# A change to a kernel

A Trainium2 kernel in raw Bass. Each change is traced through the code before it is run; then its result is given, and at the end why.

## The inputs

From the reference program:

~~~python
kernel_name = 'mk_seq_preln_d1_jaxref_r8_ea6a46'
_drawn_inputs = setup_inputs
def setup_inputs(seed: int=0):
    np.random.seed(seed)
    _w = jnp.asarray
    def _L0_attn_setup():
        import jax, jax.numpy as jnp
        import numpy as np
        NQ, NKV, HD, SW = (32, 8, 64, 64)
        QM = NQ // NKV
        def _rope_tables(L):
            inv_freq = (1.0 / 1024.0) ** jnp.linspace(0.0, 1.0, HD // 4)
            inv_freq = jnp.concatenate([inv_freq, jnp.zeros(HD // 4)])
            theta = jnp.arange(L, dtype=jnp.float32)[:, None] * inv_freq[None, :]
            return (jnp.cos(theta), jnp.sin(theta))
        def _apply_rope(x, cos, sin):
            x1, x2 = jnp.split(x, 2, axis=-1)
            return jnp.concatenate([x1 * cos + x2 * sin, -x1 * sin + x2 * cos], axis=-1)
        key = jax.random.key(seed)
        k1, k2, k3 = jax.random.split(key, 3)
        B, L, D = (1, 256, 256)
        x = jax.random.normal(k1, (B, L, D), jnp.float32)
        W_qkv = jax.random.normal(k2, (D, (NQ + 2 * NKV) * HD), jnp.float32) * 0.02
        W_out = jax.random.normal(k3, (NQ * HD, D), jnp.float32) * 0.02
        s = jnp.zeros((1, NKV, QM), jnp.float32)
        return {'x': x, 'W_qkv': W_qkv, 'W_out': W_out, 's': s}
    _L0_attn_in = _L0_attn_setup()
    def _L0_ffn_setup():
        import math
        import jax, jax.numpy as jnp
        import numpy as np
        NUM_EXPERTS = 8
        TOP_K = 2
        CAP_FACTOR = 1.25
        D_MODEL = 256
        D_HIDDEN = 1024
        B, S = (4, 256)
        key = jax.random.key(seed)
        ks = jax.random.split(key, 6)
        x = jax.random.normal(ks[0], (B, S, D_MODEL), dtype=jnp.float32)
        gating_w = jax.random.normal(ks[1], (D_MODEL, NUM_EXPERTS), dtype=jnp.float32) * (1.0 / math.sqrt(D_MODEL))
        w1 = jax.random.normal(ks[2], (NUM_EXPERTS, D_MODEL, D_HIDDEN), dtype=jnp.float32) * (1.0 / math.sqrt(D_MODEL))
        b1 = jnp.zeros((NUM_EXPERTS, D_HIDDEN), dtype=jnp.float32)
        w2 = jax.random.normal(ks[3], (NUM_EXPERTS, D_HIDDEN, D_MODEL), dtype=jnp.float32) * (1.0 / math.sqrt(D_HIDDEN))
        b2 = jnp.zeros((NUM_EXPERTS, D_MODEL), dtype=jnp.float32)
        return {'x': x, 'gating_w': gating_w, 'w1': w1, 'b1': b1, 'w2': w2, 'b2': b2}
    _L0_ffn_in = _L0_ffn_setup()
    _d = {'L0_attn_x': _L0_attn_in['x'], 'L0_attn_W_qkv': _L0_attn_in['W_qkv'], 'L0_attn_W_out': _L0_attn_in['W_out'], 'L0_attn_s': _L0_attn_in['s'], 'L0_ffn_gating_w': _L0_ffn_in['gating_w'], 'L0_ffn_w1': _L0_ffn_in['w1'], 'L0_ffn_b1': _L0_ffn_in['b1'], 'L0_ffn_w2': _L0_ffn_in['w2'], 'L0_ffn_b2': _L0_ffn_in['b2']}
    _x0 = _d['L0_attn_x']
    _d['L0_attn_x'] = jax.random.normal(jax.random.fold_in(jax.random.key(seed), 1), (4, 512, 256), dtype=_x0.dtype)
    del _x0
    return _d
def setup_inputs(seed=0):
    import zlib
    import numpy as np
    out = dict(_drawn_inputs(seed))
    spreads = {'L0_attn_s': (0.0, 0.1), 'L0_ffn_b1': (0.0, 0.1), 'L0_ffn_b2': (0.0, 0.1)}
    factors = {}
    for name, (base, spread) in spreads.items():
        noise = np.random.default_rng([zlib.crc32(name.encode()), seed]).standard_normal(out[name].shape)
        drawn = base * np.exp(spread * noise) if base else spread * noise
        out[name] = jnp.asarray(drawn.astype(out[name].dtype))
    for name, factor in factors.items():
        out[name] = (out[name] * factor).astype(out[name].dtype)
    return out
~~~

## The kernel

This version passes the check below. Parts that the changes do not touch are left out, as marked.

~~~python
from contextlib import ExitStack
import concourse.bass as bass
from concourse import mybir
from concourse.alu_op_type import AluOpType as ALU
F32 = mybir.dt.float32
F32R = mybir.dt.float32r
U32 = mybir.dt.uint32
ACT = mybir.ActivationFunctionType
AX = mybir.AxisListType.X
P = 128
B, L, D = 4, 512, 256
T = B * L
TILES = T // P
TPB = L // P
KC = D // P
NKV, QM, HD = 8, 4, 64
NQ = NKV * QM
GROUPS = B * NKV
BAND = 64
GW = QM * HD + 2 * HD
RH = HD // 4
PAIRS = QM // 2
UNITS = QM * TPB
E, HID, CAP, TOPK = 8, 1024, 640, 2
HC = HID // P
SLOTT = CAP // P
HALF = CAP // 2
EPS = 1e-5
SCALE = HD ** -0.5
MASKED = -3.0e38
NOWHERE = 1.0e6
LAG = 4
RING = 8
def moe_layer(nc, x, w_qkv, w_out, sink, gate_w, w1, b1, w2, b2, rope, out):
    ctx = ExitStack()
    with ctx:
        slot_rows = nc.dram_tensor("slot_rows", (E * CAP, D), F32, kind="Internal").ap()
        x_parts = nc.dram_tensor("x_parts", (B, P, 2 * KC * L), F32, kind="Internal").ap()
        expert_rows = nc.dram_tensor("expert_rows", (E * CAP, D), F32, kind="Internal").ap()
        def sem(name):
            return ctx.enter_context(nc.semaphore(name))
        def sb(name, shape, dt=F32, c=ctx):
            return c.enter_context(nc.sbuf_tensor(name, shape, dt))
        banks = [ctx.enter_context(nc.psum_tensor(f"bank{i}", [P, 512], F32)) for i in range(8)]
        FFN2 = banks[3:8]
        SCORE, TURN = banks[0:2], banks[2:4]
        OUT, PROJ, QTURN, KTURN = banks[4], banks[5], banks[6], banks[7]
        LN_TILES = TILES - TPB
# ... lines 49 to 60 left out
        before = sb("before", [P, P])
# ... lines 62 to 77 left out
        valid = sb("valid", [P, TPB, TOPK])
        slot_f = sb("slot_f", [P, TPB, TOPK])
        skip_f = sb("skip_f", [P, TPB, TOPK])
        scatter_idx = sb("scatter_idx", [P, TPB * TOPK], U32)
        gather_idx = sb("gather_idx", [P, TILES * TOPK], U32)
        item_w = sb("item_w", [P, TILES * TOPK])
        s_const = sem("s_const")
        s_x_in = [sem(f"s_x_in{b}") for b in range(B)]
        s_w0_in = sem("s_w0_in")
        s_wo_in = sem("s_wo_in")
        s_sink_in = sem("s_sink_in")
        s_weights_in = sem("s_weights_in")
        s_small_in = sem("s_small_in")
        s_gate_in = sem("s_gate_in")
        s_bias_in = sem("s_bias_in")
        s_rows_gone = sem("s_rows_gone")
        s_dve = sem("s_dve")
        s_pool = sem("s_pool")
        s_hi = sem("s_hi")
        s_pool2 = sem("s_pool2")
        s_ln = sem("s_ln")
        s_sink = sem("s_sink")
        s_denom = sem("s_denom")
        s_place = sem("s_place")
        s_route = sem("s_route")
# ... lines 103 to 108 left out
        s_norm_turned = sem("s_norm_turned")
        s_xT_hi = sem("s_xT_hi")
        s_xT_lo = sem("s_xT_lo")
        s_parts_out = sem("s_parts_out")
        s_wq_hi = sem("s_wq_hi")
        s_wq_lo = sem("s_wq_lo")
        s_xcur = sem("s_xcur")
        s_batch = sem("s_batch")
        s_proj = sem("s_proj")
        s_proj_out = sem("s_proj_out")
# ... lines 119 to 170 left out
        actx = ExitStack()
        w_qkv_hi = sb("w_qkv_hi", [P, KC, NKV, GW], F32R, c=actx)
        w_qkv_lo = sb("w_qkv_lo", [P, KC, NKV, GW], F32R, c=actx)
        wo_sb = sb("wo_sb", [P, NQ // 2, D], c=actx)
        xcur = sb("xcur", [P, 2, KC, L], F32R, c=actx)
        MASK_W = 2 * L - P
# ... lines 177 to 189 left out
        v_sb = [sb(f"v_sb{i}", [P, TPB, HD], c=actx) for i in range(2)]
        probs_ring = sb("probs_ring", [P, RING, L], c=actx)
        probs = [probs_ring[:, i, :] for i in range(RING)]
        probs_t = [sb(f"probs_t{h}", [P, TPB, L], c=actx) for h in range(QM)]
        neg_max = [sb(f"neg_max{i}", [P, UNITS], c=actx) for i in range(2)]
        sums = [sb(f"sums{i}", [P, UNITS], c=actx) for i in range(2)]
        sink_arg = sb("sink_arg", [P, UNITS], c=actx)
        sink_exp = sb("sink_exp", [P, UNITS], c=actx)
        denom = sb("denom", [P, UNITS], c=actx)
        recip = sb("recip", [P, UNITS], c=actx)
        recip_cols = sb("recip_cols", [P, TPB, 2, HD], c=actx)
        recip_sb = sb("recip_sb", [P, L], c=actx)
        heads_sb = sb("heads_sb", [P, PAIRS, L], c=actx)
        heads = [heads_sb[:, p, :] for p in range(PAIRS)]
        actx.close()
        mctx = ExitStack()
        w1_raw = sb("w1_raw", [P, KC, HID], c=mctx)
        w2_raw = sb("w2_raw", [P, HC, D], c=mctx)
        b1_rows = sb("b1_rows", [E * HC, P], c=mctx)
        b1_sb = sb("b1_sb", [P, E, HC], c=mctx)
        b1_cur = sb("b1_cur", [P, HC], c=mctx)
        b2_sb = sb("b2_sb", [P, E, D], c=mctx)
        w1_hi = sb("w1_hi", [P, KC, HID], F32R, c=mctx)
        w1_lo = sb("w1_lo", [P, KC, HID], F32R, c=mctx)
        w2_hi = sb("w2_hi", [P, HC, D], F32R, c=mctx)
        w2_lo = sb("w2_lo", [P, HC, D], F32R, c=mctx)
        slots = sb("slots", [P, SLOTT, D], c=mctx)
        slots_hi = sb("slots_hi", [P, KC * CAP], F32R, c=mctx)
        slots_lo = sb("slots_lo", [P, KC * CAP], F32R, c=mctx)
        hidden = [sb(f"hidden{i}", [P, CAP], c=mctx) for i in range(2)]
        hidden_hi = sb("hidden_hi", [P, HC, CAP], F32R, c=mctx)
        hidden_lo = sb("hidden_lo", [P, HC, CAP], F32R, c=mctx)
        expert_sb = sb("expert_sb", [P, SLOTT, D], c=mctx)
        gathered = [sb(f"gathered{i}", [P, TPB * TOPK, D], c=mctx) for i in range(2)]
        combined = [sb(f"combined{i}", [P, TPB, D], c=mctx) for i in range(2)]
        mctx.close()
        AHEAD = {
            "pe": [s_pv, s_y],
            "pool": [s_rows_gone],
            "dve": [s_heads, s_residual],
        }
        def start_ahead(eng, name):
            for s in AHEAD[name]:
                eng.sem_inc(s, 1)
        def later(n):
            return not isinstance(n, int) or n > 0
        def plain(eng):
            eng.sem_inc(s_passed, 1)
        x_rows = x.rearrange("b (t p) d -> p (b t) d", p=P)
        out_rows = out.rearrange("b (t p) d -> p (b t) d", p=P)
        PROJ_AT = {-15: 0, -13: 1, -11: 2, -7: 3}
        QK_AT = {-11: 0, -8: 1, -5: 2, -2: 3}
        PV_AT = {13 + 9 * p + c: (p, c) for p in range(PAIRS) for c in range(TPB)}
        SINK_AT = {8: 0, 16: 1}
        RECIP_AT = {10: 0, 17: 1}
        WIDEN_AT = {13: 0, 19: 1}
        HEADS_AT = {17: 0, 26: 1}
        Y_AT = {27: 0, 29: 1}
        def period(step, g, j, prev=True, cur=True, nxt=True, also=None, b=None):
            for n in range(UNITS):
                if cur:
                    step(n, g, j, int(nxt), b)
                if prev:
                    step(n + UNITS, g - 1, 1 - j, int(cur) + int(nxt), None)
                if nxt:
                    step(n - UNITS, g + 1, 1 - j, 2, b)
                if also:
                    also(n)
        ROUTE_FROM = -4
        def all_periods(eng, step, route):
            def route_first(b):
                return lambda n: route(n - UNITS, b, False) if n - UNITS >= ROUTE_FROM else None
            period(step, 0, 0, prev=False)
            period(step, 1, 1)
            with eng.Fori(0, B - 1) as b:
                with eng.Fori(0, NKV // 2 - 1) as i:
                    for k in range(2):
                        period(step, b * NKV + i * 2 + (k + 2), k)
                period(step, b * NKV + NKV, 0, also=route_first(b))
                period(step, b * NKV + (NKV + 1), 1, also=lambda n: route(n, b, False), b=b)
            with eng.Fori(0, NKV // 2 - 2) as i:
                for k in range(2):
                    period(step, i * 2 + (GROUPS - NKV + 2 + k), k)
            period(step, GROUPS - 2, 0)
            period(step, GROUPS - 1, 1, nxt=False)
# ... lines 275 to 277 left out
        def xT_part(n, part):
            b, t = divmod(n, TPB)
            if b == 0:
                return xcur[:, part, :, t * P:(t + 1) * P]
            return probs_t[b][:, part * KC:(part + 1) * KC, t * P:(t + 1) * P].bitcast(F32R)
        NORM_BANKS = banks[0:4]
        WQ_RAW = [(first, buf.rearrange("p h q -> p (h q)")[:, 0:KC * n * GW]
                   .rearrange("p (c s n) -> p c s n", c=KC, n=GW), n)
                  for first, buf, n in [(0, heads_sb[:, :, :], 1), (1, probs_ring[:, :, :], 5), (6, probs_t[0][:, :, :], 2)]]
        def wq_raw(a, b):
            for first, view, n in WQ_RAW:
                if first <= a and b <= first + n:
                    return view[:, :, a - first:b - first, :]
        block = ctx.enter_context(nc.Block())
        @block.sync
        def _(sp):
            sp.dma_start(x_sb[:, 0:TPB, :], x_rows[:, 0:TPB, :]).then_inc(s_x_in[0], 16)
            QW, KW = NQ * HD, NKV * HD
            parts = [(0, QM * HD, 0), (QM * HD, HD, QW), (QM * HD + HD, HD, QW + KW)]
            def load_wq(first, n, done):
                for kc in range(KC):
                    rows = w_qkv[kc * P:(kc + 1) * P, :]
                    for at, width, col in parts:
                        a = col + first * width
                        sp.dma_start(wq_raw(first, first + n)[:, kc, :, at:at + width],
                                     rows[:, a:a + n * width].rearrange("p (g n) -> p g n", n=width)).then_inc(done, 16)
            load_wq(0, 1, s_w0_in)
            sp.dma_start(rope_sb[:, :, :, :], rope).then_inc(s_small_in, 16)
            sp.wait_ge(s_w0_in, 16 * 3 * KC)
            for b in range(1, B):
                sp.dma_start(x_sb[:, b * TPB:(b + 1) * TPB, :],
                             x_rows[:, b * TPB:(b + 1) * TPB, :]).then_inc(s_x_in[b], 16)
            load_wq(1, 5, s_weights_in)
            load_wq(6, 2, s_weights_in)
            sp.dma_start(sink_all[:, :], sink.rearrange("a k m -> a (k m)").partition_broadcast(P)
                         .rearrange("p a n -> p (a n)")).then_inc(s_sink_in, 16)
            sp.dma_start(wo_sb[:, :, :], w_out.rearrange("(c p) n -> p c n", p=P)).then_inc(s_wo_in, 16)
            sp.dma_start(gate_sb[:, :, :], gate_w.rearrange("(c p) e -> p c e", p=P)).then_inc(s_gate_in, 16)
            sp.wait_ge(s_const, 3)
            sp.dma_start(slot_rows.rearrange("(p j) d -> p j d", p=P),
                         x2T[:, 0:KC, :].rearrange("p c d -> p (c d)").unsqueeze(1)
                         .broadcast_to([P, E * CAP // P, D])).then_inc(s_zero_rows, 16)
            sp.wait_ge(s_xT_lo, TPB)
            sp.sem_inc(s_batch, 1)
            for b in range(1, B):
                sp.wait_ge(s_xT_hi, (b + 1) * TPB)
                sp.wait_ge(s_xT_lo, (b + 1) * TPB)
                sp.dma_start(x_parts[b], probs_t[b][:, :, :].rearrange("p c q -> p (c q)")).then_inc(s_parts_out, 16)
            sp.wait_ge(s_proj, GROUPS * TPB)
            sp.dma_start(w1_raw[:, :, :], w1[0].rearrange("(c p) n -> p c n", p=P)).then_inc(s_w1_in, 16)
            sp.dma_start(w2_raw[:, :, :], w2[0].rearrange("(c p) n -> p c n", p=P)).then_inc(s_w2_in, 16)
            sp.wait_ge(s_residual, 2 * GROUPS + 1)
            sp.dma_start(b1_rows[:, :], b1.rearrange("e (c p) -> (e c) p", p=P)).then_inc(s_bias_in, 16)
            sp.dma_start(b2_sb[:, :, :].rearrange("p e d -> p (e d)"),
                         b2.rearrange("(a e) d -> a (e d)", a=1).partition_broadcast(P)
                         .rearrange("p a n -> p (a n)")).then_inc(s_bias_in, 16)
            sp.wait_ge(s_scattered, 16 * TILES * TOPK)
            def slots_in(e):
                sp.dma_start(slots[:, :, :], slot_rows[bass.ds(e * CAP, CAP), :]
                             .rearrange("(p j) d -> p j d", j=SLOTT)).then_inc(s_slots_in, 16)
            def rows_out(e):
                sp.wait_ge(s_expert_sb, SLOTT * e + SLOTT)
                sp.dma_start(expert_rows[bass.ds(e * CAP, CAP), :].rearrange("(p j) d -> p j d", j=SLOTT),
                             expert_sb[:, :, :]).then_inc(s_expert_out, 16)
# ... lines 342 to 363 left out
        def _(pool):
            start_ahead(pool, "pool")
            steps = [0]
            def own(ins):
                steps[0] += 1
                ins.then_inc(s_pool, 1)
                pool.wait_ge(s_pool, steps[0])
# ... lines 371 to 383 left out
            ROT_STEPS = 4
            def split(g, t):
# ... lines 386 to 390 left out
                NH = QM + 1
# ... lines 392 to 417 left out
            def keep_v(g, j):
                if later(2 * g - 2):
                    pool.wait_ge(s_pv, 2 * g - 2 + 1)
                plain(pool)
                nc.gpsimd.tensor_copy(v_sb[j][:, :, :], v_next[:, :, :]).then_inc(s_v, 1)
            pool.wait_ge(s_small_in, 16)
            def group(g, j, routed=None):
                for t in range(TPB):
                    split(g, t)
                    if routed is not None:
                        scatter(routed, t)
                keep_v(g, j)
            def scatter(b, t):
                if t == 0:
                    pool.wait_ge(s_routed, b + 1)
                plain(pool)
                for k in range(TOPK):
                    c = t * TOPK + k
                    nc.gpsimd.indirect_dma_start(
                        slot_rows, bass.IndirectOffsetOnAxis(ap=scatter_idx[:, c:c + 1], axis=0),
                        xn2[:, t, :], None, bounds_check=E * CAP - 1, oob_is_err=False).then_inc(s_scattered, 16)
# ... lines 439 to 446 left out
            for g in range(1, 4):
                group(g, g % 2)
            pool.wait_ge(s_parts_out, 16 * (B - 1))
            pool.wait_ge(s_zero_rows, 16)
            with pool.Fori(0, B - 1) as b:
                with pool.Fori(0, NKV // 2 - 2) as i:
                    for j in range(2):
                        group(b * NKV + i * 2 + (j + 4), j)
                pool.wait_ge(s_proj, b * (NKV * TPB) + NKV * TPB)
                plain(pool)
                nc.gpsimd.dma_start(xcur[:, :, :, :].rearrange("p a c q -> p (a c q)"),
                                    x_parts[bass.ds(b + 1, 1)].rearrange("a p n -> p (a n)")).then_inc(s_xcur, 16)
                pool.wait_ge(s_xcur, b * 16 + 16)
                pool.sem_inc(s_batch, 1)
                for j in range(3):
                    group(b * NKV + (NKV + j), j % 2)
                group(b * NKV + (NKV + 3), 1, routed=b)
                pool.wait_ge(s_scattered, b * (16 * TPB * TOPK) + 16 * TPB * TOPK)
                pool.sem_inc(s_rows_gone, 1)
            with pool.Fori(0, NKV // 2 - 2) as i:
                for j in range(2):
                    group(i * 2 + (GROUPS - NKV + 4 + j), j)
            for t in range(TPB):
                scatter(B - 1, t)
# ... lines 471 to 487 left out
        def _(act):
            def root(n):
                act.wait_ge(s_var, n + 1)
                nc.scalar.activation(std[:, 0:(TPB, LN_TILES)[n]], var_eps[:, 0:(TPB, LN_TILES)[n]],
                                     ACT.Sqrt).then_inc(s_std, 1)
            def norm_hi(n):
                act.wait_ge(s_norm_turned, n + 1)
                nc.scalar.activation(xT_part(n, 0), NORM_BANKS[n % 4][:, 0:D].rearrange("p (c q) -> p c q", c=KC),
                                     ACT.Copy).then_inc(s_xT_hi, 1)
            def wq_hi(a, b):
                nc.scalar.activation(w_qkv_hi[:, :, a:b, :], wq_raw(a, b), ACT.Copy).then_inc(s_wq_hi, 1)
            def proj_out(g, t):
                q = g * TPB + t
                act.wait_ge(s_proj, q + 1)
                if later(q - 1):
                    act.wait_ge(s_split, q - 1)
                if t == 0 and later(g):
                    act.wait_ge(s_v, g)
                nc.scalar.activation(qk_sb[t % 2][:, :], PROJ[:, 0:GW - HD], ACT.Copy)
                nc.scalar.activation(v_next[:, t, :], PROJ[:, GW - HD:GW], ACT.Copy).then_inc(s_proj_out, 1)
            def k_out(g, j, t):
                act.wait_ge(s_qk_turned, g * TPB + t + 1)
                nc.scalar.activation(k_st[j][:, :, t * P:(t + 1) * P],
                                     KTURN[:, 0:2 * P].rearrange("p (s q) -> p s q", s=2),
                                     ACT.Copy).then_inc(s_k_ready, 1)
            def act_step(n, g, j, follow, routed):
                if n in PROJ_AT:
                    proj_out(g, PROJ_AT[n])
                if n in QK_AT:
                    k_out(g, j, QK_AT[n])
                if n - 1 in WIDEN_AT:
                    p = WIDEN_AT[n - 1]
# ... lines 520 to 522 left out
                    nc.scalar.activation(recip_sb[:, :], QTURN[:, :], ACT.Copy).then_inc(s_recip_sb, 1)
                if 0 <= n < UNITS:
                    act.wait_ge(s_neg_max, g * UNITS + n + 1)
                    nc.scalar.activation(probs[n % RING][:, :], probs[n % RING][:, :], ACT.Exp,
                                         bias=neg_max[j][:, n:n + 1], scale=-1.0,
                                         accum_out=sums[j][:, n:n + 1]).then_inc(s_probs, 1)
                u = n - LAG
                if 0 <= u < UNITS and u % 2 == 1:
                    h, t = divmod(u, TPB)
                    act.wait_ge(s_turned, g * UNITS + u + 1)
                    if later(2 * g - 1 + h // 2):
                        act.wait_ge(s_pv, 2 * g - 1 + h // 2 + 1)
                    nc.scalar.activation(probs_t[h][:, :, t * P:(t + 1) * P],
                                         TURN[1][:, :].rearrange("p (c q) -> p c q", c=TPB),
                                         ACT.Copy).then_inc(s_probs_t[1], 1)
                if n in SINK_AT:
                    p = SINK_AT[n]
                    act.wait_ge(s_sink_arg, 2 * g + p + 1)
                    nc.scalar.activation(sink_exp[:, 8 * p:8 * p + 8], sink_arg[:, 8 * p:8 * p + 8],
                                         ACT.Exp).then_inc(s_sink_exp, 1)
            act.wait_ge(s_w0_in, 16 * 3 * KC)
            wq_hi(0, 1)
            root(0)
            for n in range(TPB):
                norm_hi(n)
            for t in range(2):
                proj_out(0, t)
            act.wait_ge(s_weights_in, 16 * 6 * KC)
            wq_hi(1, 2)
            root(1)
            wq_hi(2, 6)
            proj_out(0, 2)
            for n in range(TPB, 2 * TPB):
                norm_hi(n)
            k_out(0, 0, 0)
            for n in range(2 * TPB, 3 * TPB):
                norm_hi(n)
            proj_out(0, 3)
            k_out(0, 0, 1)
            for n in range(3 * TPB, 4 * TPB):
                norm_hi(n)
            wq_hi(6, 8)
            k_out(0, 0, 2)
            k_out(0, 0, 3)
            act.wait_ge(s_parts_out, 16 * (B - 1))
            def act_route(r, b, last):
                if r == 0:
                    act.wait_ge(s_var, b + 3)
                    nc.scalar.activation(std[:, 0:TPB], var_eps[:, 0:TPB], ACT.Sqrt).then_inc(s_std, 1)
                if r == 3:
                    act.wait_ge(s_zero_rows, 16)
                if r in (3, 4):
                    half = r - 3
                    act.wait_ge(s_norm2_turned, b * 2 + half + 1)
                    nc.scalar.activation(x2T[:, half * 4:half * 4 + 4, :],
                                         KTURN[:, :].rearrange("p (c q) -> p c q", c=4),
                                         ACT.Copy).then_inc(s_x2T, 1)
                if r == 7:
                    act.wait_ge(s_shifted, b + 1)
                    nc.scalar.activation(gates[:, :, :], gates[:, :, :], ACT.Exp).then_inc(s_gate_exp, 1)
# ... lines 583 to 588 left out
            def w1_split(e):
                act.wait_ge(s_w1_in, e * 16 + 16)
                if later(e):
                    act.wait_ge(s_hidden, e * HC)
                nc.scalar.activation(w1_hi[:, :, :], w1_raw[:, :, :], ACT.Copy).then_inc(s_w1_hi, 1)
                if later(e):
                    act.wait_ge(s_relu, e * HC)
                nc.scalar.activation(b1_cur[:, :], b1_sb[:, bass.ds(e, 1), :].rearrange("p a c -> p (a c)"),
                                     ACT.Copy).then_inc(s_b1, 1)
            def w2_split(e):
                act.wait_ge(s_w2_in, e * 16 + 16)
                if later(e):
                    act.wait_ge(s_expert, e * SLOTT)
                nc.scalar.activation(w2_hi[:, :, :], w2_raw[:, :, :], ACT.Copy).then_inc(s_w2_hi, 1)
            def slots_split(e):
                for c in range(3):
                    act.wait_ge(s_slots_turned, e * 3 + (c + 1))
                    n0, n1 = c * 512, min(KC * CAP, c * 512 + 512)
                    nc.scalar.activation(slots_hi[:, n0:n1], banks[c][:, 0:n1 - n0],
                                         ACT.Copy).then_inc(s_slots_hi, 1)
            def relus(e, with_w2):
                act.wait_ge(s_b1, e + 2)
                for c in range(HC):
# ... lines 612 to 619 left out
                    ins.then_inc(s_relu, 1)
                    if c == 1 and with_w2:
                        w2_split(e)
            w1_split(0)
# ... lines 624 to 631 left out
        def _(dve):
            start_ahead(dve, "dve")
            LN_STEPS = [0, 2 * TPB + 5, 2 * TPB + 5 + 2 * LN_TILES + 5]
# ... lines 635 to 655 left out
            def normalise(n, t):
                if n >= TPB:
                    dve.wait_ge(s_norm_turned, n - TPB + 1)
                nc.vector.tensor_scalar(xn2[:, n % TPB, :], x_sb[:, n, :], mean_var[:, t, 0:1],
                                        rstd[:, t:t + 1], ALU.subtract, ALU.mult).then_inc(s_norm, 1)
            def norm_lo(n):
                dve.wait_ge(s_xT_hi, n + 1)
                nc.vector.tensor_tensor(xT_part(n, 1), NORM_BANKS[n % 4][:, 0:D].rearrange("p (c q) -> p c q", c=KC),
                                        xT_part(n, 0).bitcast(F32), ALU.subtract).then_inc(s_xT_lo, 1)
            def wq_lo(a, b, n):
                dve.wait_ge(s_wq_hi, n)
                nc.vector.tensor_tensor(w_qkv_lo[:, :, a:b, :], wq_raw(a, b), w_qkv_hi[:, :, a:b, :].bitcast(F32),
                                        ALU.subtract).then_inc(s_wq_lo, 1)
            def q_out(g, j, t):
                dve.wait_ge(s_qk_turned, g * TPB + t + 1)
                nc.vector.tensor_copy(q_st[j][:, :, t * P:(t + 1) * P],
                                      QTURN[:, :].rearrange("p (h q) -> p h q", h=QM)).then_inc(s_q_ready, 1)
            def sinks(g, j):
                cols = sink_all[:, bass.ds((g % NKV) * QM, QM)]
                nc.vector.tensor_copy(sink_cur[:, j, :], cols).then_inc(s_sink, 1)
                nc.vector.tensor_scalar(sink_neg[:, j, :], cols, -1.0, None, ALU.mult).then_inc(s_sink, 1)
            def dve_step(n, g, j, follow, routed):
                if n == -1:
                    sinks(g, j)
                if 0 <= n < UNITS:
                    U = g * UNITS + n
# ... lines 682 to 685 left out
                    if later(U - RING + 1):
                        dve.wait_ge(s_turned, U - RING + 1)
                    plain(dve)
                    nc.vector.tensor_tensor_reduce(
                        probs[n % RING][:, :], SCORE[n % 2][:, :], mask[:, L - P - t * P:2 * L - P - t * P], -SCALE, sink_neg[:, j, h:h + 1],
                        ALU.add, ALU.min, neg_max[j][:, n:n + 1]).then_inc(s_neg_max, 1)
                u = n - LAG
                if 0 <= u < UNITS and u % 2 == 0:
                    h, t = divmod(u, TPB)
                    dve.wait_ge(s_turned, g * UNITS + u + 1)
                    if later(2 * g - 1 + h // 2):
                        dve.wait_ge(s_pv, 2 * g - 1 + h // 2 + 1)
                    nc.vector.tensor_copy(probs_t[h][:, :, t * P:(t + 1) * P],
                                          TURN[0][:, :].rearrange("p (c q) -> p c q", c=TPB)
                                          ).then_inc(s_probs_t[0], 1)
                if n in SINK_AT:
                    p = SINK_AT[n]
                    dve.wait_ge(s_neg_max, g * UNITS + 8 * p + 8)
                    nc.vector.tensor_tensor(
                        sink_arg[:, 8 * p:8 * p + 8].rearrange("p (h t) -> p h t", t=TPB),
                        neg_max[j][:, 8 * p:8 * p + 8].rearrange("p (h t) -> p h t", t=TPB),
                        sink_cur[:, j, 2 * p:2 * p + 2].unsqueeze(2).broadcast_to([P, 2, TPB]),
                        ALU.add).then_inc(s_sink_arg, 1)
                if n in RECIP_AT:
                    p = RECIP_AT[n]
# ... lines 711 to 719 left out
                    nc.vector.tensor_copy(recip_cols[:, :, :, :],
                                          recip[:, 8 * p:8 * p + 8].rearrange("p (h t) -> p t h", t=TPB)
                                          .unsqueeze(3).broadcast_to([P, TPB, 2, HD])).then_inc(s_recip, 1)
                if n in HEADS_AT:
                    p = HEADS_AT[n]
                    dve.wait_ge(s_pv, 2 * g + p + 1 + 1)
                    dve.wait_ge(s_recip_sb, 2 * g + p + 1)
                    if later(2 * g):
                        dve.wait_ge(s_y, 2 * g + 1)
                    nc.vector.tensor_tensor(heads[p][:, :], OUT[:, :], recip_sb[:, :], ALU.mult).then_inc(s_heads, 1)
                if n - 1 in Y_AT:
                    half = Y_AT[n - 1]
                    dve.wait_ge(s_y, 2 * g + half + 1 + 1)
                    if later(2 * g):
                        dve.wait_ge(s_residual, 2 * g + 1)
                    rows = x_sb[:, bass.ds((g // NKV) * TPB + 2 * half, 2), :]
                    nc.vector.tensor_tensor(rows, rows, PROJ[:, :].rearrange("p (t d) -> p t d", t=2),
                                            ALU.add).then_inc(s_residual, 1)
                if n in QK_AT:
                    q_out(g, j, QK_AT[n])
            nc.vector.memset(placed[:, :], 0.0).then_inc(s_place, 1)
            layernorm(0, 0, TPB)
            for n in range(TPB):
                normalise(n, n)
            wq_lo(0, 1, 1)
            for n in range(TPB):
                norm_lo(n)
            layernorm(1, TPB, LN_TILES)
            for b in range(1, B):
                for n in range(b * TPB, b * TPB + TPB):
                    normalise(n, n - TPB)
                if b == 1:
                    wq_lo(1, 2, 2)
                for n in range(b * TPB, b * TPB + TPB):
                    norm_lo(n)
                q_out(0, 0, b - 1)
            wq_lo(2, 6, 3)
            q_out(0, 0, 3)
            dve.wait_ge(s_sink_in, 16)
            sinks(0, 0)
            wq_lo(6, 8, 4)
            dve.wait_ge(s_parts_out, 16 * (B - 1))
            def dve_route(r, b, last):
                def step(ins, n):
                    ins.then_inc(s_route, 1)
                    dve.wait_ge(s_route, b * 12 + n)
                def ln(ins, n):
                    ins.then_inc(s_ln, 1)
                    dve.wait_ge(s_ln, b * 13 + (LN_STEPS[2] + n))
                if r < 0:
                    t = r - ROUTE_FROM
                    dve.wait_ge(s_residual, b * (2 * NKV) + (2 * NKV + t // 2))
                    plain(dve)
                    ln(nc.vector.bn_stats(stats[:, t, :], x_sb[:, bass.ds(b * TPB + t, 1), :]
# ... lines 774 to 784 left out
                if r == 2:
                    ln(nc.vector.tensor_scalar(newton[:, 0:TPB], newton[:, 0:TPB], -0.5, 1.5, ALU.mult, ALU.add), 12)
                    ln(nc.vector.tensor_tensor(rstd[:, 0:TPB], rstd0[:, 0:TPB], newton[:, 0:TPB], ALU.mult), 13)
                    dve.wait_ge(s_rows_gone, b + 1)
                if r in (2, 3):
                    for t in (2 * r - 4, 2 * r - 3):
# ... lines 791 to 859 left out
            def slots_split(e):
                for c in range(3):
                    n0, n1 = c * 512, min(KC * CAP, c * 512 + 512)
                    dve.wait_ge(s_slots_hi, e * 3 + (c + 1))
                    nc.vector.tensor_tensor(slots_lo[:, n0:n1], banks[c][:, 0:n1 - n0],
                                            slots_hi[:, n0:n1].bitcast(F32), ALU.subtract).then_inc(s_slots_lo, 1)
            def hidden_split(e):
                if later(e):
                    dve.wait_ge(s_expert, e * SLOTT)
                for c in range(HC):
                    n = e * HC + c
                    dve.wait_ge(s_relu, n + 1)
                    nc.vector.tensor_copy(hidden_hi[:, c, :], hidden[c % 2][:, :]).then_inc(s_hidden_hi, 1)
                    dve.wait_ge(s_hidden_hi, n + 1)
                    nc.vector.tensor_tensor(hidden_lo[:, c, :], hidden[c % 2][:, :],
                                            hidden_hi[:, c, :].bitcast(F32), ALU.subtract).then_inc(s_hidden_lo, 1)
            def rows_out(e):
                if later(e):
                    dve.wait_ge(s_expert_out, e * 16)
                for s in range(SLOTT):
                    dve.wait_ge(s_expert, e * SLOTT + (s + 1))
                    nc.vector.tensor_tensor(expert_sb[:, s, :], FFN2[s][:, 0:D],
                                            b2_sb[:, bass.ds(e, 1), :].rearrange("p a d -> p (a d)"),
                                            ALU.add).then_inc(s_expert_sb, 1)
# ... lines 884 to 911 left out
        def _(pe):
            start_ahead(pe, "pe")
            pe.wait_ge(s_const, 2)
            def turn_norm(n):
                pe.wait_ge(s_norm, n + 1)
                if n >= 4:
                    pe.wait_ge(s_xT_lo, n - 3)
                for kc in range(KC):
                    ins = nc.tensor.transpose(NORM_BANKS[n % 4][:, kc * P:(kc + 1) * P],
                                              xn2[:, n % TPB, kc * P:(kc + 1) * P], identity[:, :])
                ins.then_inc(s_norm_turned, 1)
            def project(g, t, routed=None):
                q = g * TPB + t
                if t == 0:
                    pe.wait_ge(s_batch, (g // NKV) + 1)
                    if later(2 * g - 4):
                        pe.wait_ge(s_residual, 2 * g - 4 + 1)
                if later(q):
                    pe.wait_ge(s_proj_out, q)
                if t == 3 and routed is not None:
                    pe.wait_ge(s_shifted, routed + 1)
                for kc in range(KC):
                    for m, (part, w) in enumerate([(0, w_qkv_hi), (0, w_qkv_lo), (1, w_qkv_hi)]):
                        ins = nc.tensor.matmul(PROJ[:, 0:GW], xcur[:, part, kc, t * P:(t + 1) * P],
                                               w[:, kc, bass.ds(g % NKV, 1), :].rearrange("p a n -> p (a n)"),
                                               start=(kc == 0 and m == 0), stop=(kc == KC - 1 and m == 2))
                ins.then_inc(s_proj, 1)
            def turn_qk(g, t, routed=None):
                q = g * TPB + t
                pe.wait_ge(s_split, q + 1)
                if later(q):
                    pe.wait_ge(s_q_ready, q)
                    pe.wait_ge(s_k_ready, q)
                if t == 0 and later(2 * g - 2):
                    pe.wait_ge(s_recip_sb, 2 * g - 2)
                if t == 3 and later(2 * g - 1):
                    pe.wait_ge(s_recip_sb, 2 * g - 1)
                if t == 0 and routed is not None:
                    pe.wait_ge(s_x2T, routed * 2 + 2)
                src = qk_split[t % 2]
                for h in range(QM):
                    nc.tensor.transpose(QTURN[:, h * P:(h + 1) * P].bitcast(F32R), src[:, h * P:(h + 1) * P],
                                        identity_r[:, :])
                for s in range(2):
                    ins = nc.tensor.transpose(KTURN[:, s * P:(s + 1) * P].bitcast(F32R),
                                              src[:, (QM + s) * P:(QM + s + 1) * P], identity_r[:, :])
                ins.then_inc(s_qk_turned, 1)
            def pe_step(n, g, j, follow, routed):
                if 0 <= n < UNITS:
                    h, t = divmod(n, TPB)
                    U = g * UNITS + n
# ... lines 963 to 980 left out
                if n in PROJ_AT:
                    project(g, PROJ_AT[n], routed)
                if n in WIDEN_AT:
                    p = WIDEN_AT[n]
                    pe.wait_ge(s_recip, 2 * g + p + 1)
                    if follow:
                        pe.wait_ge(s_q_ready, (g + 1) * TPB + (3 if p == 0 else 4))
                    if later(2 * g + p):
                        pe.wait_ge(s_recip_sb, 2 * g + p)
# ... lines 990 to 993 left out
                    ins.then_inc(s_recip_wide, 1)
                if n in PV_AT:
                    p, c = PV_AT[n]
                    if c == 0:
                        for s in range(2):
# ... lines 999 to 1004 left out
                    for hh in range(2):
                        ins = nc.tensor.matmul(OUT[hh * HD:(hh + 1) * HD, :], v_sb[j][:, c, :],
                                               probs_t[2 * p + hh][:, c, :], start=(c == 0), stop=(c == TPB - 1))
                    if c == TPB - 1:
                        ins.then_inc(s_pv, 1)
                if n in Y_AT:
                    half = Y_AT[n]
                    pe.wait_ge(s_heads, 2 * g + 2 + 1)
                    if half == 0 and follow == 2:
                        pe.wait_ge(s_proj_out, (g + 3) * TPB)
                    if later(2 * g + half):
                        pe.wait_ge(s_residual, 2 * g + half + 1)
                    for tt in range(2):
                        t = 2 * half + tt
                        for p in range(PAIRS):
                            ins = nc.tensor.matmul(
                                PROJ[:, tt * D:(tt + 1) * D], heads[p][:, t * P:(t + 1) * P],
                                wo_sb[:, bass.ds((g % NKV) * PAIRS + p, 1), :].rearrange("p a n -> p (a n)"),
                                start=(p == 0), stop=(p == PAIRS - 1))
                    ins.then_inc(s_y, 1)
                if n in QK_AT:
                    turn_qk(g, QK_AT[n], routed)
            for n in range(TPB):
                turn_norm(n)
            pe.wait_ge(s_wq_lo, 1)
            for t in range(2):
                project(0, t)
            project(0, 2)
            for n in range(TPB, 2 * TPB):
                turn_norm(n)
            turn_qk(0, 0)
            for n in range(2 * TPB, 3 * TPB):
                turn_norm(n)
            project(0, 3)
            turn_qk(0, 1)
            for n in range(3 * TPB, 4 * TPB):
                turn_norm(n)
            turn_qk(0, 2)
            turn_qk(0, 3)
            pe.wait_ge(s_wq_lo, 4)
            pe.wait_ge(s_wo_in, 16)
            pe.wait_ge(s_gate_in, 16)
            pe.wait_ge(s_const, 4)
            def pe_route(r, b, last):
                if r in (3, 4):
                    half = r - 3
                    pe.wait_ge(s_norm2, b * TPB + (2 * half + 2))
                    if half == 1:
                        pe.wait_ge(s_x2T, b * 2 + 1)
                    elif not last:
                        pe.wait_ge(s_k_ready, b * (NKV * TPB) + (NKV + 2) * TPB)
                    for m in range(2 * KC):
                        t, kc = 2 * half + m // KC, m % KC
# ... lines 1058 to 1060 left out
                if r == 6:
                    pe.wait_ge(s_x2T, b * 2 + 2)
                    if not last:
                        pe.wait_ge(s_proj_out, b * (NKV * TPB) + ((NKV + 2) * TPB + 3))
                    for t in range(TPB):
                        for kc in range(KC):
# ... lines 1067 to 1069 left out
                if r == 11:
                    pe.wait_ge(s_count, b + 1)
                    if last:
                        pe.wait_ge(s_heads, 2 * GROUPS + 1)
                    else:
                        pe.wait_ge(s_heads, b * (2 * NKV) + (2 * (NKV + 1) + 1))
                    for t in range(TPB + 1):
                        for s in range(t):
# ... lines 1078 to 1087 left out
            def turn_slots(e):
                pe.wait_ge(s_slots_in, e * 16 + 16)
                if later(e):
                    pe.wait_ge(s_slots_lo, e * 3)
                    pe.wait_ge(s_hidden, e * HC)
                for m in range(KC * SLOTT):
                    kc, s = divmod(m, SLOTT)
                    ins = nc.tensor.transpose(banks[m // 4][:, (m % 4) * P:(m % 4 + 1) * P],
                                              slots[:, s, kc * P:(kc + 1) * P], identity[:, :])
                    if m % 4 == 3 or m == KC * SLOTT - 1:
                        ins.then_inc(s_slots_turned, 1)
            W1X = [(w1_hi, slots_hi), (w1_hi, slots_lo), (w1_lo, slots_hi)]
            W2X = [(hidden_hi, w2_hi), (hidden_hi, w2_lo), (hidden_lo, w2_hi)]
            def to_hidden(e):
                pe.wait_ge(s_slots_lo, e * 3 + 3)
                pe.wait_ge(s_w1_lo, e + 1)
                for c in range(HC):
                    n = e * HC + c
                    if c < 2 and later(e):
                        pe.wait_ge(s_expert_sb, e * SLOTT - (2 if c == 0 else 0))
                    if later(n - 1):
                        pe.wait_ge(s_relu, n - 1)
                    for half in range(2):
                        for kc in range(KC):
                            for m, (w, a) in enumerate(W1X):
                                at = kc * CAP + half * HALF
                                ins = nc.tensor.matmul(banks[4 + 2 * (c % 2) + half][:, 0:HALF],
                                                       w[:, kc, c * P:(c + 1) * P], a[:, at:at + HALF],
                                                       start=(kc == 0 and m == 0), stop=(kc == KC - 1 and m == 2))
                    ins.then_inc(s_hidden, 1)
            def to_rows(e):
                pe.wait_ge(s_w2_lo, e + 1)
                for s in range(SLOTT):
                    for c in range(HC):
                        if s == 0:
                            pe.wait_ge(s_hidden_lo, e * HC + (c + 1))
                        for m, (a, w) in enumerate(W2X):
                            ins = nc.tensor.matmul(FFN2[s][:, 0:D], a[:, c, s * P:(s + 1) * P], w[:, c, :],
                                                   start=(c == 0 and m == 0), stop=(c == HC - 1 and m == 2))
                    ins.then_inc(s_expert, 1)
# ... lines 1128 to 1138 left out
def rope_tables():
    import numpy as np
    freq = (np.float32(1.0 / 1024.0) ** np.linspace(0.0, 1.0, RH, dtype=np.float32)).astype(np.float32)
    theta = np.arange(L, dtype=np.float32)[:, None] * freq[None, :]
    tables = np.stack([np.cos(theta), np.sin(theta), -np.sin(theta)], axis=1).astype(np.float32)
    return np.ascontiguousarray(tables.reshape(TPB, P, 3, RH).transpose(1, 0, 2, 3))
_INS = ["L0_attn_x", "L0_attn_W_qkv", "L0_attn_W_out", "L0_attn_s", "L0_ffn_gating_w",
        "L0_ffn_w1", "L0_ffn_b1", "L0_ffn_w2", "L0_ffn_b2"]
def kernel(**inputs):
# ... lines 1148 to 1152 left out
    for name in _INS:
        a = np.ascontiguousarray(inputs[name])
        arrays[f"in_{name}"] = a
        args.append(nc.dram_tensor(f"in_{name}", a.shape, F32, kind="ExternalInput").ap())
    arrays["rope"] = rope_tables()
    args.append(nc.dram_tensor("rope", arrays["rope"].shape, F32, kind="ExternalInput").ap())
    args.append(nc.dram_tensor("out", (B, L, D), F32, kind="ExternalOutput").ap())
# ... lines 1160 to 1163 left out
~~~

## The check

Each version is built for the chip and then run in the instruction-level simulator with its race detector on. The run must end, and the outputs must be finite and agree with the reference within bounds. A version can fail by a data race, a semaphore race, a deadlock, NaN or inf, wrong values, a read of memory that it has not written, or a refusal by the build. The simulator fills memory that was never written with NaN and refuses most reads of bytes that still belong to an earlier tile. The race detector takes semaphore waits and drains, with what follows from them, as order. Queue order serves between TensorE's matmuls and transposes, except in the row-tile case below; on another engine it does not order a compute instruction's write after an earlier compute instruction's read, whatever the distance. It also counts as data races, when nothing orders them, two engines on one PSUM bank and 32-partition quadrant, reads included; two matmuls from different row tiles of one tiling mode into one bank and quadrant; and two Pool instructions in which different Q7 cores both read or both write the same 16 partitions, the cores being counted from each operand's start partition. A wait on an engine's compute instruction covers its earlier compute instructions. Most reads of SBUF or PSUM bytes last written under another tensor's name are refused, padding included.

## Change 1, to the kernel above

~~~diff
--- before.py
+++ after.py
@@ -243,8 +243,8 @@
         SINK_AT = {8: 0, 16: 1}
         RECIP_AT = {10: 0, 17: 1}
         WIDEN_AT = {13: 0, 19: 1}
-        HEADS_AT = {17: 0, 26: 1}
-        Y_AT = {27: 0, 29: 1}
+        HEADS_AT = {17: 0, 25: 1}
+        Y_AT = {28: 0, 30: 1}
         def period(step, g, j, prev=True, cur=True, nxt=True, also=None, b=None):
             for n in range(UNITS):
                 if cur:
~~~

### Trace

1. Hunk 1 has two lines. `HEADS_AT` moves pair 1 from step 26 to 25: the DVE write of `heads[1]` from OUT (banks[4]), with waits on `s_pv`, `s_recip_sb`, `s_y` and an increment of `s_heads`. `Y_AT` moves both halves one step later, 27/29 to 28/30: the PE matmuls into PROJ (banks[5]), `s_y`, and the DVE add tested by `n - 1 in Y_AT`, which reads PROJ, updates `x_sb` and increments `s_residual`. No shape or allocation changes.

2. Steps to loop trips. `period` runs `step(n, g)`, then `step(n + UNITS, g - 1)`, then `step(n - UNITS, g + 1)`, then `also(n)`. With UNITS = 16, step 25 is trip 9 of the following period, the PE half steps 28/30 are trips 12/14, and the DVE adds at 29/31 are trips 13/15 (before: 12/14). Step 31 is the last one that `period` yields, so no add is dropped.

3. Does heads at 25 come too early? `PV_AT` for p=1 covers 22..25, and c=3 at 25 fires `s_pv`. DVE waits for `2 * g + p + 1 + 1` = 2g+3, which is 1 ahead plus 2(g+1): exactly that increment. `dve.wait_ge(s_recip_sb, 2 * g + p + 1)` needs 2g+2, and act widens pair 1 at n-1 = 19. In `pe_step`, PV precedes nothing that needs heads until Y at 28, which waits `s_heads` 2g+3. The OUT read is ordered after the matmuls by the `s_pv` wait. This part closes; the part of `pe_step` around PV is left out.

4. Does the PROJ bank stay ordered? In the period of group g, Y of g-1 waits `s_proj_out` for (g-1+3)*4 = (g+2)*4, all four projections of g+1, the last at step -7, trip 9. Y at trip 12 is after it. Half 1 waits `s_residual` 2(g-1)+2, given by half 0's add. The next `project(g+2, 0)` is at trip 1 of the next period and waits `2 * g - 4 + 1` with its own g, i.e. 2g+1 here: 1 ahead plus 2 for each group through g-1, including the add at trip 15. PE issues half 1 at trip 14 and DVE passes its half 0 add at trip 13, so an ordinary period advances.

5. Who else waits on `s_residual`? The routing of batch b does. `period(step, b * NKV + NKV, 0, also=route_first(b))` calls `route(n - UNITS, b, False)` once `n - UNITS >= ROUTE_FROM`, that is trips 12..15 with r = -4..-1. In `dve_route`, `t = r - ROUTE_FROM` and `dve.wait_ge(s_residual, b * (2 * NKV) + (2 * NKV + t // 2))`.

6. Is the producer ahead of that wait on the same queue? Take b=0: the period has cur g=8 and prev g=7. `start_ahead` gives 1, and groups 0..6 give 14, total 15. At trip 12, t=0 waits for 16. The sixteenth increment is group 7's half 0 add. In the old code that was DVE step 28, trip 12, issued by the prev step just before `also(12)`. Now it is step 29, trip 13, behind the wait.

7. Can another engine supply the sixteenth? In the printed lines `s_residual` is raised only by the `start_ahead` of "dve" and by the `.then_inc(s_residual, 1)` of this add, both on DVE. SP, PE and dve_route only wait on it. So DVE stands at a wait for an increment that its own later instruction makes.

8. The others then stop too. PE can issue Y half 0 at trip 12, but half 1 at trip 14 needs `s_residual` 16; its score work also runs out without DVE's reductions. The second wait has the same fault: t=2 at trip 14 wants 17, while half 1's add is at trip 15. Within a queue a blocked wait holds everything behind it; no schedule steps around this.

9. Other route waits: `pe.wait_ge(s_heads, b * (2 * NKV) + (2 * (NKV + 1) + 1))` at r=11 needs 19 for b=0, reached when group 8's pair 1 is written at trip 9 of the next period, before trip 11. That one would close, but is never reached. The omitted parts of `dve_route` and `all_periods` do not enter the count above.

10. Ranking: the self-wait in `dve_route` at trip 12 of the period of group 8 is certain on every schedule. The earlier periods show no unordered access in the printed lines: heads close on `s_pv`, PROJ on `s_proj_out` and `s_residual`. The forecast is a hang.

Verdict before the run: it deadlocks (chance of passing: 2 in 100).

### Result

The version deadlocked.

~~~text
DeadlockException: Deadlock detected!
simulate(): machine quiescent with 23 timeline(s) still parked — deadlock:
  Core 0: DVE waits for an instruction of its own.
  The program has branches, so an instruction said to be still to come may never run.
  Core 0: DVE is stuck at I-4064 (EventSemaphore, just before kernel.py:773): s_residual (Sem157) is 15 and must be >= 16. DVE I-3575 (TensorTensor, kernel.py:736) adds 1 on each pass of its loop, and DVE is stuck in that loop at I-4064; 17 more instructions would add to it.
  Core 0: PL is stuck at I-883 (RegisterAlu, just before kernel.py:399): s_proj_out (Sem137) is 40 and must be >= 41. ACT I-1752 (Activation, kernel.py:507) adds 1 on each pass of its loop, and ACT is stuck in that loop at I-2158; 27 more instructions would add to it.
  Core 0: SP is stuck at I-93 (DM
~~~

## Trying a fix

Steps 5 to 7 found this fault. The message's DVE I-4064, just before line 773, is the wait of `dve_route`: `s_residual` is 15, 16 wanted, and I-3575, the add at line 736, follows it. `Y_AT` set it off. A repair must put both adds before the route waits again.

~~~diff
--- before.py
+++ after.py
@@ -728,6 +728,6 @@
                         dve.wait_ge(s_y, 2 * g + 1)
                     nc.vector.tensor_tensor(heads[p][:, :], OUT[:, :], recip_sb[:, :], ALU.mult).then_inc(s_heads, 1)
-                if n - 1 in Y_AT:
-                    half = Y_AT[n - 1]
+                if n in Y_AT:
+                    half = Y_AT[n]
                     dve.wait_ge(s_y, 2 * g + half + 1 + 1)
                     if later(2 * g):
~~~

The adds return to trips 12 and 14, each before its route wait, so 16 and 17 are reached; both changed tables stay. The new risk is that DVE now waits for `s_y` from PE's same trip. PE issues Y there after its current-group step, whose scores DVE already needed, and its heads and projections date from trip 9. Waits and counts are unchanged, so no race is added. The left-out score lines and the source of `s_count` carry the remaining risk. Chance of passing: 88 in 100.

The patched version passed the check.

The pass confirms that adds at steps 28 and 30 meet the routing waits; the patched version was not run on a chip. It cures the fault but gives up the later adds and the step between PE's product and DVE's add. "I-3575, the add at line 736, follows it" is inexact: 3575 precedes 4064 in the loop, and the add that is wanted is a later copy from the same line.

## Why change 1 failed

DVE runs its stream in order, so a wait cannot be met by an increment that comes later in that stream; the message reports just this with "DVE waits for an instruction of its own". Before the change the add ran in the prev step of trip 12, ahead of `also`; the change put it in trip 13, behind the wait for 16. A chip would hang too: the Trainium skill's "Debugging Trainium Hangs" page lists unsatisfiable semaphore waits as a cause of hangs. The failing version was not run on a chip.

The trace in hindsight. Steps 6 and 7 hold and decided it. Step 7's claim about who raises `s_residual` covered printed lines alone, and the message bears it out by calling this a wait for an instruction of DVE's own. Step 8's second wait, for 17 at trip 14, recounts correctly; it was not reached, and the patched version has half 1's add at trip 14, before that wait. The early heads of step 3 are not to blame: the patched version keeps `HEADS_AT` at 25 with PV ending at 25.

To carry over. When a software-pipelined step table moves a producer later, find waits on its semaphore that the same engine issues at fixed trips, and count the increments issued before each of them, including in the rarer routing periods.
